# A change to a kernel

A Trainium2 kernel in raw Bass for eight cores. Each change is traced through the code before it is run; then its result is given, and at the end why.

## The inputs

From the reference program:

~~~python
kernel_name = 'mk_hybrid_d1_jaxref_r8_df8f11'
~~~

The reference program's inputs, by name, type and shape, before any split over the cores:

~~~text
L0_attn_a_x: float32 [4, 1024, 128]
L0_attn_a_w_qkv: float32 [128, 384]
L0_attn_a_w_out: float32 [128, 128]
L0_attn_a_b_out: float32 [128]
L0_attn_a_gamma: float32 [128]
L0_attn_a_beta: float32 [128]
L0_attn_b_norm_w: float32 [128]
L0_attn_b_skip_w: float32 [256, 128]
L0_attn_b_in_w: float32 [256, 128]
L0_attn_b_conv_w: float32 [256, 1, 4]
L0_attn_b_conv_b: float32 [256]
L0_attn_b_wd1: float32 [64, 256]
L0_attn_b_wd2: float32 [256, 64]
L0_attn_b_wd2_b: float32 [256]
L0_attn_b_wb: float32 [16, 256]
L0_attn_b_wc: float32 [16, 256]
L0_attn_b_A_log: float32 [256, 16]
L0_attn_b_W_D: float32 [256]
L0_attn_b_out_w: float32 [128, 256]
L0_ffn_w_router: float32 [128, 8]
L0_ffn_fc1_w: float32 [8, 128, 256]
L0_ffn_fc2_w: float32 [8, 128, 128]
L0_ffn_gate_w: float32 [128, 256]
L0_ffn_up_w: float32 [128, 256]
L0_ffn_down_w: float32 [256, 128]
~~~

## The kernel

This version passes the check below. Parts that the changes do not touch are left out, as marked.

~~~python
from contextlib import ExitStack
import concourse.bass as bass
from concourse import mybir
F32 = mybir.dt.float32
F32R = mybir.dt.float32r
BF16 = mybir.dt.bfloat16
ALU = mybir.AluOpType
ACT = mybir.ActivationFunctionType
AX_X = mybir.AxisListType.X
CORES = 8
BATCHES, S, D = 4, 1024, 128
P = 128
TB = S // P
HALF = S // 2
HALVES = S // HALF
CT = HALF // P
H, HD = 16, 8
HG = 4
GROUPS = H // HG
STRIP = P // HG
TERMS = STRIP // HD
E, TOPK, I = 8, 2, 128
NE = E + 2
PARTS = 3
ME, MN, MR, MC = 256, 16, 64, 4
MT = ME // P
UNITS = MN * MT
LOW = MR + 2 * MN
# ... lines 29 to 31 left out
VW = HD + 1
# ... lines 33 to 42 left out
class Tokens:
    def __init__(self, nc, ctx, name):
        sb = lambda n, s: ctx.enter_context(nc.sbuf_tensor(f"{name}_{n}", s, F32))
        sem = lambda n: ctx.enter_context(nc.semaphore(f"{name}_{n}"))
# ... lines 47 to 50 left out
    def take(self, dve, tiles, src):
# ... lines 52 to 58 left out
        dve.tensor_scalar(self.var_eps[:, r], self.moments[:, r, 1], LN_EPS, None, ALU.add).then_inc(self.var_ready, 1)
# ... lines 60 to 68 left out
RING = 3
WARM_START = 8
W_RING = 6
# ... lines 72 to 86 left out
    for (which, half), m in zip(COMPACT, COMPACT_AT):
# ... lines 88 to 95 left out
def attention(nc, k, a, ff):
    with ExitStack() as ctx:
        sb = lambda n, s, d=F32: ctx.enter_context(nc.sbuf_tensor("att_" + n, s, d))
        pb = lambda n, w: ctx.enter_context(nc.psum_tensor("att_" + n, [P, w], F32))
        sem = lambda n: ctx.enter_context(nc.semaphore("att_" + n))
# ... lines 101 to 112 left out
        oT = sb("oT", [P, 2, HALF])
        den, inv_den = sb("den", [P, CT, HG]), sb("inv_den", [P, CT, HG])
        scores = [pb(f"scores{j}", 2 * HALF) for j in range(RING)]
        psO, psM = pb("psO", HALF), pb("psM", HALF)
# ... lines 117 to 119 left out
        projected, high_ready, first_split = sem("projected"), sem("high_ready"), sem("first_split")
# ... lines 121 to 124 left out
        o_copied, o_turned, o_steps, o_done = sem("o_copied"), sem("o_turned"), sem("o_steps"), sem("o_done")
        block = ctx.enter_context(nc.Block())
        ff.psX = ff.psY = psM
# ... lines 128 to 146 left out
        def _(sp):
            for h in range(HALVES):
                src = a["x"][halves[h]].rearrange("(t p) d -> p t d", p=P)
                sp.dma_start(k.x[:, tiles[h][0]:tiles[h][-1] + 1], src).then_inc(k.x_loaded[h], 16)
            sp.wait_ge(weights_loaded, 4 * 16)
            for dst, name in ((k.b_out, "b_out"), (k.gamma, "gamma"), (k.beta, "beta"), (k.before, "before")):
                sp.dma_start(dst[:, :], a[name].broadcast_to([P, a[name].shape[1]])).then_inc(k.consts_loaded, 16)
            k.load_ffn_weights(sp)
            for n, (which, half) in enumerate(COMPACT):
                cols = halves[half]
                for part, ready in enumerate((compact_high, compact_low)):
                    sp.wait_ge(ready, n + 1)
                    for term in STRIP_TERMS[which][part]:
                        sp.dma_start(strip_rows[which][:, term, :, cols], two_terms[:, n, part].bitcast(F32)).then_inc(strips_stored, 16)
                sp.wait_ge(strips_stored, (n + 1) * TERMS * 16)
                first, last = STRIP_GROUPS[n]
                src = strip_rows[which][first * HG:last * HG, :, :, cols].rearrange("(g j) t c s -> (j t c) g s", j=HG)
                sp.dma_start(qk[which][:, first:last, cols].bitcast(F32), src).then_inc(strips_loaded[n], 16)
            k.load_ssm_weights(sp)
        @block.gpsimd
        def _(pool):
# ... lines 168 to 172 left out
            def split_weight(n):
# ... lines 174 to 176 left out
                pool.tensor_tensor(w_low, wide, w_high.bitcast(F32), ALU.subtract).then_inc(k.w_low_ready, 1)
            def spread_parts():
                pool.wait_ge(k.ident_loaded, 16)
                pool.tensor_copy(k.ident_b[:, :], k.ident[:, :]).then_inc(k.spread_ready, 1)
                pool.wait_ge(k.consts_loaded, k.consts_total)
                pool.tensor_copy(k.spread[:, :, :], k.part_rows[:, :].unsqueeze(2).broadcast_to([P, E, P])).then_inc(k.spread_ready, 1)
# ... lines 183 to 188 left out
            over = lambda v: v[:, :].unsqueeze(1).broadcast_to([P, TB, D])
            pool.tensor_tensor(k.xn[:, :, :], xn[:, :, :], over(k.b_out), ALU.add).then_inc(k.xn_kept, 1)
            pool.tensor_tensor(k.x[:, :, :], k.x[:, :, :], over(k.beta), ALU.add).then_inc(k.beta_added, 1)
# ... lines 192 to 196 left out
            for t in range(MC):
                pool.tensor_tensor(k.conv_w[:, t], k.in_w[:, :], k.conv_w[:, t], ALU.mult).then_inc(k.made_ready, 1)
            pool.tensor_tensor(k.w_d_diag[:, :, :], k.ident[:, :].unsqueeze(1).broadcast_to([P, MT, P]),
                               k.w_d[:, :].unsqueeze(2).broadcast_to([P, MT, P]), ALU.mult).then_inc(k.w_d_ready, 1)
            pool.wait_ge(k.exp_a, 1)
            pool.tensor_scalar(k.neg_a[:, :, :], k.neg_a[:, :, :], -1.0, 1.0, ALU.mult, ALU.mult).then_inc(k.neg_a_ready, 1)
# ... lines 203 to 206 left out
        def _(act):
            act.dma_start(k.ident[:, :], a["ident"]).then_inc(k.ident_loaded, 16)
            act.dma_start(k.minus_half[:, :], a["minus_half"]).then_inc(k.half_loaded, 16)
            for dst, name in ((low_rows[:, :], "low_rows"), (w_qk["k"][:, :, :], "w_k"), (w_qk["q"][:, :, :], "w_q"), (w_v[:, :], "w_v")):
                act.dma_start(dst, a[name]).then_inc(weights_loaded, 16)
            def v_out(h):
# ... lines 213 to 215 left out
                act.copy(out, v_place[h].rearrange("p (t h d) -> p t h d", t=CT, d=HD)).then_inc(v_ready, 1)
# ... lines 217 to 222 left out
            def o_out(b):
                act.wait_ge(valued, (b + 1) * TB)
                if b >= 2:
                    act.wait_ge(o_turned, b - 1)
                act.copy(oT[:, b % 2], psO[:, :]).then_inc(o_copied, 1)
            for h in range(HALVES):
                act.wait_ge(xn_turned, h + 1)
                act.copy(xnT[:, halves[h]], scores[0][:, halves[h]]).then_inc(xnT_ready, 1)
            def high_out(n, made):
# ... lines 232 to 234 left out
                act.copy(high[:, n % 2], project_place(n)).then_inc(high_ready, 1)
# ... lines 236 to 239 left out
            for m in range(STEPS + 1):
# ... lines 241 to 251 left out
                if kind == "compact":
                    n = COMPACT.index(tuple(what))
                    act.wait_ge(projected, projected_by(m - 1))
                    act.copy(two_terms[:, n, 0], psM[:, :]).then_inc(compact_high, 1)
# ... lines 256 to 261 left out
        def _(dve):
# ... lines 263 to 274 left out
            def split(n):
                which, g, half = projects[n]
                low = 2 + low_of[which]
                dve.wait_ge(high_ready, n + 1)
                dve.scalar_tensor_tensor(out=qk[which][:, g, halves[half]], in0=high[:, n % 2].bitcast(F32),
                                         scalar=low_rows[:, low:low + 1], in1=project_place(n),
                                         op0=ALU.mult, op1=ALU.add).then_inc(first_split, 1)
            for n in range(len(FIRST)):
                split(n)
            def relu(u):
# ... lines 285 to 287 left out
                dve.tensor_scalar(w[:, u % W_RING], scores[u % RING][:, :].rearrange("p (h q) -> p h q", h=2), SCALE, 0.0,
                                  ALU.mult, ALU.max).then_inc(dve_relu, 1)
            step = Chain(o_steps)
            def normalise(b):
                t = psM[:, :].rearrange("p (t h c) -> p t h c", t=CT, h=HG)
                dve.wait_ge(o_turned, b + 1)
                step.did(dve.tensor_scalar(den[:, :, :], t[:, :, :, HD], KERN_EPS, None, ALU.add))
# ... lines 295 to 299 left out
                dve.tensor_tensor(out, t[:, :, :, 0:HD], inv_den[:, :, :].unsqueeze(3).broadcast_to([P, CT, HG, HD]),
                                  ALU.mult).then_inc(o_done, 1)
            for m in range(STEPS + 1):
# ... lines 303 to 310 left out
                if kind == "compact":
                    n = COMPACT.index(tuple(what))
                    dve.wait_ge(compact_high, n + 1)
                    dve.tensor_tensor(two_terms[:, n, 1], psM[:, :], two_terms[:, n, 0].bitcast(F32), ALU.subtract).then_inc(compact_low, 1)
# ... lines 315 to 319 left out
        def _(pe):
# ... lines 321 to 325 left out
            def project_v(h):
                for j in range(CT):
                    mm = pe.matmul(v_place[h][:, j * P:(j + 1) * P], xnT[:, (h * CT + j) * P:(h * CT + j + 1) * P], w_v[:, :], start=True, stop=True)
                mm.then_inc(v_projected, 1)
            pe.wait_ge(ones_set, 1)
            ones = v_in[:, 0:CT, 0:P]
            for _ in range(WARM_START):
                pe.matmul(psO[:, :], ones[:, 0], ones, start=True, stop=True)
            pe.wait_ge(k.ident_loaded, 16)
            for h in range(HALVES):
                pe.wait_ge(xn_ready, (h + 1) * CT)
                for t in tiles[h]:
                    mm = pe.transpose(scores[0][:, t * P:(t + 1) * P], xn[:, t], k.ident[:, :])
                mm.then_inc(xn_turned, 1)
# ... lines 340 to 345 left out
            def score(m):
# ... lines 347 to 349 left out
                for pair in range(2):
# ... lines 351 to 359 left out
                    for j in range(2):
                        r = slice((2 * pair + j) * STRIP, (2 * pair + j + 1) * STRIP)
                        mm = pe.matmul(scores[u % RING][:, j * HALF:(j + 1) * HALF], qk["k"][r, g, kt * P:(kt + 1) * P],
                                       qk["q"][r, g, halves[half]], start=True, stop=True)
                    mm.then_inc(scored, 1)
            def values(m):
                g, kt, b = m // TB % GROUPS, m % TB, m // TB
                if kt == 0:
                    pe.wait_ge(v_ready, HALVES)
                    if b:
                        pe.wait_ge(o_copied, b)
                wait_relu(pe, 2 * m)
                wait_relu(pe, 2 * m + 1)
                for j in range(HG):
                    mm = pe.matmul(psO[j * STRIP:(j + 1) * STRIP, :], v_in[:, kt, (g * HG + j) * VW:(g * HG + j) * VW + STRIP], w[:, (2 * m + j // 2) % W_RING, j % 2],
                                   start=(kt == 0), stop=(kt == TB - 1))
                mm.then_inc(valued, 1)
            def turn(b):
                pe.wait_ge(o_copied, b + 1)
                for t in range(CT):
                    mm = pe.transpose(psM[:, t * P:(t + 1) * P], oT[:, b % 2, t * P:(t + 1) * P], k.ident[:, :])
                mm.then_inc(o_turned, 1)
# ... lines 382 to 410 left out
ORDER = tuple(range(E, NE)) + tuple(range(E))
SHARED = NE - E
WARM, WARM_LOW = 18, 7
RING_H = 3
# ... lines 415 to 417 left out
class Experts:
    def __init__(self, nc, k, ctx, name, first_tile, chunks, after_attention):
        sb = lambda n, s, d=F32: ctx.enter_context(nc.sbuf_tensor(name + "_" + n, s, d))
        sem = lambda n: ctx.enter_context(nc.semaphore(name + "_" + n))
        self.nc, self.k, self.name, self.first_tile, self.chunks, self.after_attention = nc, k, name, first_tile, chunks, after_attention
        self.in_tokens = Tokens(nc, ctx, name + "_in")
        self.xn = sb("xn", [P, CT, D])
        self.xnT = [sb("xnT_" + n, [P, chunks, HALF], F32R) for n in ("high", "low")]
        self.logit, self.rank, self.taken, self.taken_logit = (sb(n, [P, CT, E]) for n in ("logit", "rank", "taken", "taken_logit"))
        self.above, self.equal = sb("above", [P, CT, E, E]), sb("equal", [P, CT, E, E])
        self.logit_sum = sb("logit_sum", [P, CT])
        self.margin, self.half_tanh, self.share, self.rest = (sb(n, [P, CT, E]) for n in ("margin", "half_tanh", "share", "rest"))
        self.parts, self.partsT = sb("parts", [P, CT, P], BF16), sb("partsT", [P, chunks, HALF], BF16)
# ... lines 431 to 439 left out
        if after_attention:
            self.out_tokens = Tokens(nc, ctx, name + "_out")
            self.headsT, self.y, self.yn = sb("headsT", [P, HALF]), sb("y", [P, CT, D]), sb("yn", [P, CT, D])
# ... lines 443 to 450 left out
    def chunk(self, t, c):
        return t[:, self.first_tile + c * CT:self.first_tile + (c + 1) * CT]
# ... lines 453 to 458 left out
    def add_normed(self, pool, c):
        x, yn = self.chunk(self.k.x, c), self.yn
        pool.wait_ge(self.out_tokens.rstd_ready, c + 1)
        pool.wait_ge(self.scaled_ready, (c + 1) * CT)
        for j, t in enumerate(self.tiles(c)):
            pool.tensor_scalar(yn[:, j], yn[:, j], self.out_tokens.rstd[:, t:t + 1], 1.0, ALU.mult, ALU.mult).then_inc(self.yn_ready, 1)
        pool.wait_ge(self.yn_ready, (c + 1) * CT)
        pool.wait_ge(self.k.beta_added, 1)
        pool.tensor_tensor(x, x, yn[:, :, :], ALU.add).then_inc(self.x_added, 1)
    def heads_out(self, act, c):
        act.wait_ge(self.heads_turned, c + 1)
        act.copy(self.headsT[:, :], self.psX[:, :]).then_inc(self.headsT_ready, 1)
    def xn_out(self, act, c):
        act.wait_ge(self.xn_turned, c + 1)
        act.copy(self.xnT[0][:, c], self.psX[:, :]).then_inc(self.xnT_ready, 1)
# ... lines 474 to 476 left out
    def parts_out(self, act, c):
        act.wait_ge(self.parts_turned, c + 1)
        act.copy(self.partsT[:, c], self.psX[:, 0:HALF // 2].bitcast(BF16)).then_inc(self.partsT_ready, 1)
    def out_sum(self, dve, c):
        dve.wait_ge(self.k.xn_kept, 1)
        dve.wait_ge(self.heads_projected, c + 1)
        dve.tensor_tensor(self.y[:, :, :], self.psY[:, :].rearrange("p (t d) -> p t d", d=D), self.chunk(self.k.xn, c), ALU.add).then_inc(self.y_taken, 1)
# ... lines 484 to 486 left out
    def out_scale(self, dve, c):
# ... lines 488 to 490 left out
        for j, t in enumerate(self.tiles(c)):
            dve.scalar_tensor_tensor(out=self.yn[:, j], in0=self.y[:, j], scalar=self.out_tokens.moments[:, t, 0:1], in1=self.k.gamma[:, :],
                                     op0=ALU.subtract, op1=ALU.mult).then_inc(self.scaled_ready, 1)
# ... lines 494 to 503 left out
    def xn_low(self, dve, c):
        dve.wait_ge(self.xnT_ready, c + 1)
        dve.tensor_tensor(self.xnT[1][:, c], self.psX[:, :], self.xnT[0][:, c].bitcast(F32), ALU.subtract).then_inc(self.xn_low_ready, 1)
    def compare(self, dve, c):
        dve.wait_ge(self.routed, c + 1)
        dve.tensor_copy(self.logit[:, :, :], self.psY[:, 0:CT * E].rearrange("p (t e) -> p t e", e=E)).then_inc(self.logit_taken, 1)
        dve.wait_ge(self.logit_taken, c + 1)
        of = self.logit[:, :, :].unsqueeze(3).broadcast_to([P, CT, E, E])
        other = self.logit[:, :, :].unsqueeze(2).broadcast_to([P, CT, E, E])
        self.step.did(dve.tensor_tensor(self.above[:, :, :, :], other, of, ALU.is_gt))
        self.step.did(dve.tensor_tensor(self.equal[:, :, :, :], other, of, ALU.is_equal))
    def rank_experts(self, dve, c):
        above, equal, step = self.above[:, :, :, :], self.equal[:, :, :, :], self.step
        before = self.k.before[:, :].rearrange("p (a b) -> p a b", a=E).unsqueeze(1).broadcast_to([P, CT, E, E])
        dve.wait_ge(self.k.consts_loaded, self.k.consts_total)
        step.wait(dve)
        step.did(dve.tensor_tensor(equal, equal, before, ALU.mult))
        step.wait(dve)
        step.did(dve.tensor_tensor(above, above, equal, ALU.add))
        step.wait(dve)
        step.did(dve.tensor_reduce(self.rank[:, :, :], above, AX_X, ALU.add))
    def take_experts(self, dve, c):
# ... lines 526 to 529 left out
        step.did(dve.tensor_tensor(self.taken_logit[:, :, :], self.logit[:, :, :], self.taken[:, :, :], ALU.mult))
        step.wait(dve)
        step.did(dve.tensor_reduce(self.logit_sum[:, :], self.taken_logit[:, :, :], AX_X, ALU.add))
        step.wait(dve)
        dve.scalar_tensor_tensor(out=self.margin[:, :, :], in0=self.logit_sum[:, :].unsqueeze(2).broadcast_to([P, CT, E]),
                                 scalar=-0.5, in1=self.logit[:, :, :], op0=ALU.mult, op1=ALU.add).then_inc(self.margin_ready, 1)
    def split_shares(self, dve, c):
# ... lines 537 to 539 left out
        step.did(dve.tensor_scalar(share, self.half_tanh[:, :, :], 0.5, 0.5, ALU.mult, ALU.add))
        step.wait(dve)
        step.did(dve.tensor_tensor(share, share, self.taken[:, :, :], ALU.mult))
# ... lines 543 to 545 left out
        step.did(dve.tensor_copy(parts[:, :, 0:E], share))
        step.wait(dve)
        step.did(dve.tensor_tensor(rest, share, parts[:, :, 0:E], ALU.subtract))
        step.wait(dve)
        step.did(dve.tensor_copy(parts[:, :, E:2 * E], rest))
        step.wait(dve)
        dve.tensor_tensor(parts[:, :, 2 * E:3 * E], rest, parts[:, :, E:2 * E], ALU.subtract).then_inc(self.parts_ready, 1)
    def product(self, pe, out, w, x):
        for n, (i, j) in enumerate(((0, 0), (1, 0), (0, 1))):
            mm = pe.matmul(out, w[i], x[j], start=(n == 0), stop=(n == 2))
        return mm
    def turn_heads(self, pe, c):
        if c:
            pe.wait_ge(self.partsT_ready, c)
        for j, t in enumerate(self.tiles(c)):
            mm = pe.transpose(self.psX[:, j * P:(j + 1) * P], self.k.heads[:, t], self.k.ident[:, :])
        mm.then_inc(self.heads_turned, 1)
    def project_heads(self, pe, c):
# ... lines 564 to 567 left out
        for j in range(CT):
            cols = slice(j * P, (j + 1) * P)
            mm = pe.matmul(self.psY[:, cols], self.headsT[:, cols], self.k.w_out[:, :], start=True, stop=True)
        mm.then_inc(self.heads_projected, 1)
    def turn_xn(self, pe, c):
# ... lines 573 to 576 left out
            pe.wait_ge(self.partsT_ready, c)
        for j in range(CT):
            mm = pe.transpose(self.psX[:, j * P:(j + 1) * P], self.xn[:, j], self.k.ident[:, :])
        mm.then_inc(self.xn_turned, 1)
    def route(self, pe, c):
        pe.wait_ge(self.xn_low_ready, c + 1)
        pe.wait_ge(self.k.w_low_ready, len(self.k.ffn_split))
        if self.after_attention:
            pe.wait_ge(self.y_taken, c + 1)
        for j in range(CT):
            mm = self.product(pe, self.psY[:, j * E:(j + 1) * E], [x[:, c, j * P:(j + 1) * P] for x in self.xnT],
                              [w[:, :] for w in self.k.w_router_parts])
        mm.then_inc(self.routed, 1)
    def turn_parts(self, pe, c):
        pe.wait_ge(self.k.spread_ready, 2)
        pe.wait_ge(self.parts_ready, c + 1)
        pe.wait_ge(self.xn_low_ready, c + 1)
        for j in range(CT):
            mm = pe.transpose(self.psX[:, j * P // 2:(j + 1) * P // 2].bitcast(BF16), self.parts[:, j], self.k.ident_b[:, :])
        mm.then_inc(self.parts_turned, 1)
    def run(self, first_done, out=None, beside=None):
        nc, k, chunks, after_attention = self.nc, self.k, self.chunks, self.after_attention
        with ExitStack() as ctx:
            sb = lambda n, s, d=F32: ctx.enter_context(nc.sbuf_tensor(self.name + "_" + n, s, d))
            pb = lambda n: ctx.enter_context(nc.psum_tensor(self.name + "_" + n, [P, HALF], F32))
            sem = lambda n: ctx.enter_context(nc.semaphore(self.name + "_" + n))
            silu, hidden = sb("silu", [P, 2, HALF]), sb("hidden", [P, RING_H, HALF])
            hidden_high, hidden_low = sb("hidden_high", [P, RING_H, HALF], F32R), sb("hidden_low", [P, RING_H, HALF], F32R)
            oT = sb("oT", [P, HALF])
            psP, psG = [pb("psP0"), pb("psP1")], [pb("psG0"), pb("psG1")]
            psC, psO = pb("psC"), pb("psO")
            self.psX, self.psY = pb("psX"), pb("psY")
            p_ready, g_ready, c_ready = sem("p_ready"), sem("g_ready"), sem("c_ready")
            silu_ready, shared_out, hidden_ready = sem("silu_ready"), sem("shared_out"), sem("hidden_ready")
            high_ready, low_ready, down_done = sem("high_ready"), sem("low_ready"), sem("down_done")
            o_copied, o_turned, o_added = sem("o_copied"), sem("o_turned"), sem("o_added")
            self.o_added = o_added
            block = ctx.enter_context(nc.Block())
            w1, w2 = k.w1_parts, k.w2_parts
            def each_expert(eng, stages, body, stages_first=False):
                for c in range(chunks):
                    for s in range(NE):
                        if not stages_first:
                            body(c, s)
                        if c + 1 < chunks:
                            next_stages(eng, stages, c, s)
                        if stages_first:
                            body(c, s)
            def next_stages(eng, stages, c, s):
# ... lines 626 to 648 stand in the diff
                    self.zero_parts(pool)
# ... lines 650 to 659 stand in the diff
            @block.scalar
            def _(act):
                def gate(c, s):
                    n = c * NE + s
# ... lines 664 to 676 stand in the diff
                        gate(*ahead(c, s, 2))
# ... lines 678 to 687 stand in the diff
                    gate(0, 1)
                else:
                    self.xn_out(act, 0)
                    gate(0, 0)
                    self.tanh(act, 0)
                    gate(0, 1)
                    self.parts_out(act, 0)
                each_expert(act, self.act_stages, body)
            @block.vector
# ... lines 697 to 721 stand in the diff
                else:
                    self.in_stats(dve, 0)
                    self.in_norm(dve, 0)
                    self.xn_low(dve, 0)
                    self.compare(dve, 0)
                    self.rank_experts(dve, 0)
                    self.take_experts(dve, 0)
                    hide(0, 0)
                    self.split_shares(dve, 0)
                hide(0, 1)
                each_expert(dve, self.dve_stages, body, True)
            @block.tensor
            def _(pe):
                pe.wait_ge(k.w_low_ready, len(k.ffn_split))
                pe.wait_ge(k.spread_ready, 2)
                def up(c, s):
                    n, e = c * NE + s, ORDER[s]
                    pe.wait_ge(self.xn_low_ready, c + 1)
                    if n >= 2:
                        pe.wait_ge(hidden_ready, n - 1)
                    x = [half[:, c] for half in self.xnT]
                    self.product(pe, psP[s % 2][:, :], [w[:, e, 0:I] for w in w1], x).then_inc(p_ready, 1)
                    self.product(pe, psG[s % 2][:, :], [w[:, e, I:2 * I] for w in w1], x).then_inc(g_ready, 1)
                def share_out(c, s):
                    if s >= SHARED:
                        m = c * E + s - SHARED
                        pe.wait_ge(self.partsT_ready, c + 1)
                        if m:
                            pe.wait_ge(shared_out, m)
# ... lines 751 to 771 stand in the diff
                def body(c, s):
                    if ahead(c, s, 2):
                        share_out(*ahead(c, s, 2))
                    if ahead(c, s, 3):
                        up(*ahead(c, s, 3))
                    down(c, s)
                    if beside and c == chunks - 1:
                        beside.at(pe, "pe", s)
                    if s == NE - 1:
                        turn_out(c)
                if first_done:
                    up(0, 0)
                    self.turn_heads(pe, 1)
                    up(0, 1)
                    self.project_heads(pe, 1)
                else:
                    warm(WARM)
                    self.turn_xn(pe, 0)
                    warm(WARM_LOW)
                    self.route(pe, 0)
                    up(0, 0)
                    up(0, 1)
                up(0, 2)
                if not first_done:
                    self.turn_parts(pe, 0)
                each_expert(pe, self.pe_stages, body)
SSM_RING, ROWS, PARTS_OUT, LAG = 4, 4, 3, 1
WARM_OWN = 4
BANKS, SPREADS = 3, 3
PAD = 4
SOFT_STEPS = MT + 2
UNITS = [(h, n) for h in range(HALVES) for n in range(MN)]
OWN_AT = [UNITS.index((HALVES - 1, n)) for n in range(MN)]
OWN = OWN_AT[0]
FEED_ON_DVE = {0, 1, 3, 7, 11} | {OWN + n for n in range(MN) if n not in (1, 4, 6, 9, 11, 13)}
FEED_ON_POOL = [i not in FEED_ON_DVE for i in range(len(UNITS))]
FEED_PLACE = [sum(FEED_ON_POOL[v] == FEED_ON_POOL[i] for v in range(i)) for i in range(len(UNITS))]
POOL_FEEDS = [i for i in range(len(UNITS)) if FEED_ON_POOL[i]]
EARLY_FEEDS = sum(i < OWN for i in POOL_FEEDS)
FEEDS_AHEAD = {0: (0, 1), 1: (3,), 6: (7,), 9: (11,), 15: (16,)}
OUT_ON_DVE = MN - 2, MN - 1
OUT_ON_POOL = [n not in OUT_ON_DVE for n in range(MN)]
OUT_PLACE_POOL = [n for n in range(MN) if OUT_ON_POOL[n]]
OUT_PLACE = [sum(OUT_ON_POOL[v] == OUT_ON_POOL[n] for v in range(n)) for n in range(MN)]
EARLY_SPREADS = [i for i in range(OWN) if not FEED_ON_POOL[i]]
OWN_SPREADS = [n for n in range(MN) if not FEED_ON_POOL[OWN + n]]
AT_DECAY = dict(normalise=3, xT_out=5, channels_out=15, low_out=16, magnitude=19, soften=21)
SPREAD_AT = ("first", "first", "turn", "convolve") + ("last",) * (len(EARLY_SPREADS) - 4)
CONVOLVE_AT = 1, 6
AT_UNIT = dict(make_delta=14, feed_own=15, store=10)
class StateSpace:
    BESIDE = dict(take=0, root=1, normalise=1, turn=2, xT_out=3, convolve0=3, convolve1=4,
                  channels0=5, channels1=5, lower=5, low_out=6, raise_z=6, magnitude=7, soften=8, make_delta=8, suffix=9)
    def __init__(self, nc, k, ctx, experts):
        sb = lambda n, s, d=F32: ctx.enter_context(nc.sbuf_tensor("ssm_" + n, s, d))
        sem = lambda n: ctx.enter_context(nc.semaphore("ssm_" + n))
# ... lines 828 to 831 left out
        self.xr, self.xT, self.xs = sb("xr", [P, CT, D]), sb("xT", [P, HALVES, PAD + HALF]), sb("xs", [P, MT, S])
# ... lines 833 to 839 left out
        self.low_done, self.low_ready, self.bc_stored = sem("low_done"), sem("low_ready"), sem("bc_stored")
# ... lines 841 to 845 left out
        self.halves = [slice(h * HALF, (h + 1) * HALF) for h in range(HALVES)]
        self.tiles = [list(range(h * CT, (h + 1) * CT)) for h in range(HALVES)]
        self.rows = [slice(h * CT, (h + 1) * CT) for h in range(HALVES)]
    def take(self, dve, h):
# ... lines 850 to 856 left out
        dve.tensor_scalar(self.squares[:, 0, r], var, LN_EPS, None, ALU.add).then_inc(self.squares_ready, 1)
        dve.tensor_scalar(self.squares[:, 1, r], var, 1.0 + LN_EPS, LN_EPS * LN_EPS, ALU.mult, ALU.add).then_inc(self.squares_ready, 1)
        dve.tensor_scalar(self.neg_mean[:, r], self.moments[:, r, 0], -1.0, None, ALU.mult).then_inc(self.squares_ready, 1)
# ... lines 860 to 870 left out
    def scaled(self, pool, out, t, root):
        return pool.tensor_scalar(out, self.k.x[:, t], self.neg_mean[:, t:t + 1], self.roots[:, root, t:t + 1], ALU.add, ALU.mult)
# ... lines 873 to 878 left out
    def turn(self, pe, h, psT):
        pe.wait_ge(self.xr_ready, (h + 1) * CT)
        for j in range(CT):
            mm = pe.transpose(psT[:, j * P:(j + 1) * P], self.xr[:, j], self.k.ident[:, :])
        mm.then_inc(self.turned, 1)
# ... lines 884 to 886 left out
    def convolve(self, pe, h, e, psC):
# ... lines 888 to 890 left out
        for t in range(MC):
            first = PAD + 1 - MC + t
            mm = pe.matmul(psC[:, :], self.k.conv_w[:, t, e * P:(e + 1) * P], self.xT[:, h, first:first + HALF], start=(t == 0), stop=(t == MC - 1))
        mm.then_inc(self.conv_done, 1)
    def channels_out(self, act, h, e, psC):
        act.wait_ge(self.conv_done, h * MT + e + 1)
        act.activation(self.xs[:, e, self.halves[h]], psC[:, :], ACT.Silu, bias=self.k.conv_b[:, e:e + 1]).then_inc(self.xs_ready, 1)
    def lower(self, pe, h, psL):
        for e in range(MT):
            pe.wait_ge(self.xs_ready, h * MT + e + 1)
            mm = pe.matmul(psL[0:LOW, :], self.k.w_low[:, e], self.xs[:, e, self.halves[h]], start=(e == 0), stop=(e == MT - 1))
        mm.then_inc(self.low_done, 1)
    def low_out(self, act, h, psL):
        act.wait_ge(self.low_done, h + 1)
        act.copy(self.k.low[0:LOW, self.halves[h]], psL[0:LOW, :]).then_inc(self.low_ready, 1)
    def store_bc(self, sp, h):
        sp.wait_ge(self.low_ready, h + 1)
        sp.dma_start(self.k.bc_rows[:, self.halves[h]], self.k.low[MR:LOW, self.halves[h]]).then_inc(self.bc_stored, 16)
        sp.wait_ge(self.bc_stored, (h + 1) * 16)
    def load_b(self, sp, i):
        h, n = UNITS[i]
        row = FEED_PLACE[i] % ROWS
        sp.dma_start(self.b_all[:, row], self.k.bc_rows[n:n + 1, self.halves[h]].broadcast_to([P, HALF])).then_inc(self.b_loaded[row], 16)
    def raise_z(self, pe, h, psZ):
        pe.wait_ge(self.low_ready, h + 1)
# ... lines 916 to 929 left out
    def make_delta(self, dve, h, psZ):
        dve.wait_ge(self.soft_ready, (h + 1) * SOFT_STEPS)
        for e in range(MT):
            dve.scalar_tensor_tensor(out=self.delta[:, e, self.halves[h]], in0=psZ[e][:, :], scalar=0.0, in1=self.soft[:, e],
                                     op0=ALU.max, op1=ALU.add).then_inc(self.delta_ready, 1)
    def add_up(self, dve):
        first = self.halves[0]
        dve.wait_ge(self.suffix_set, 1 + MT)
        for e in range(MT):
            dve.wait_ge(self.delta_ready, e + 1)
            later = self.delta[:, e, first]
            dve.tensor_tensor_scan(self.suffix[:, e, HALF - 2::-1], self.one[:, 0:1].broadcast_to([P, HALF - 1]), later[:, HALF - 1:0:-1],
                                   0.0, ALU.mult, ALU.add).then_inc(self.suffix_ready, 1)
            dve.scalar_tensor_tensor(out=self.dx[:, e, first], in0=self.delta[:, e, first], scalar=self.k.keep[:, 0:1],
                                     in1=self.xs[:, e, first], op0=ALU.mult, op1=ALU.mult).then_inc(self.dx_ready, 1)
    def feed_on_pool(self, pool, i):
        cols, place = self.halves[UNITS[i][0]], FEED_PLACE[i]
# ... lines 947 to 949 left out
        pool.tensor_tensor(self.feed[:, i % SSM_RING], self.dx[:, :, cols], b, ALU.mult).then_inc(self.pool_feed, 1)
    def feed_own(self, dve):
        cols = self.halves[HALVES - 1]
        for e in range(MT):
            dve.wait_ge(self.delta_ready, (HALVES - 1) * MT + e + 1)
            dve.tensor_tensor(self.dx[:, e, cols], self.delta[:, e, cols], self.xs[:, e, cols], ALU.mult).then_inc(self.dx_ready, 1)
    def at(self, eng, name, s):
        ff = self.experts
        psX, psY = ff.psX, ff.psY
        here = [stage for stage in self.BESIDE if self.BESIDE[stage] == s]
        if name == "dve":
            if "take" in here:
# ... lines 962 to 965 left out
                eng.wait_ge(ff.o_added, 1)
                self.take(eng, 0)
            if "make_delta" in here:
                self.make_delta(eng, 0, (psX, psY))
# ... lines 970 to 976 left out
        if name == "pe":
            if "turn" in here:
                eng.wait_ge(ff.partsT_ready, ff.chunks)
                self.turn(eng, 0, psX)
            if "convolve0" in here:
                eng.wait_ge(ff.o_added, 1)
                eng.wait_ge(ff.logit_taken, ff.chunks)
                self.convolve(eng, 0, 0, psY)
            if "convolve1" in here:
                self.convolve(eng, 0, 1, psX)
            if "lower" in here:
                self.lower(eng, 0, psY)
            if "raise_z" in here:
                self.raise_z(eng, 0, (psX, psY))
        if name == "act":
            if "xT_out" in here:
                self.xT_out(eng, 0, psX)
            if "channels0" in here:
                self.channels_out(eng, 0, 0, psY)
            if "channels1" in here:
                self.channels_out(eng, 0, 1, psX)
            if "low_out" in here:
                self.low_out(eng, 0, psY)
            if "magnitude" in here:
                eng.preload_act_table_set("natural_log_exp_and_others")
                self.magnitude(eng, 0, (psX, psY))
            if "soften" in here:
                self.soften(eng, 0)
        if name == "sp":
# ... lines 1006 to 1008 left out
    def run(self):
        nc, k, xs, xT, halves = self.nc, self.k, self.xs, self.xT, self.halves
        delta, dx, feed, suffix = self.delta, self.dx, self.feed, self.suffix
        with ExitStack() as ctx:
            sb = lambda n, s, d=F32: ctx.enter_context(nc.sbuf_tensor("ssm_" + n, s, d))
            pb = lambda n: ctx.enter_context(nc.psum_tensor("ssm_" + n, [P, HALF], F32))
            sem = lambda n: ctx.enter_context(nc.semaphore("ssm_" + n))
            resid, gate = sb("resid", [P, CT, D]), sb("gate", [P, MT, HALF])
# ... lines 1017 to 1019 left out
            part = sb("part", [P, PARTS_OUT, MT, HALF])
            psD, psX = [pb(f"psD{j}") for j in range(BANKS)], [pb(f"psX{j}") for j in range(2 + SPREADS)]
            psT, psC, psL, psZ = psX[0], psX[1:3], psX[1], psX[2:4]
            psY, psB, psOut = psX[0:2], psX[2:], psD
            early_place = [psX[4], psX[3], psX[4], psX[3]] + [psX[4]] * (len(EARLY_SPREADS) - 4)
# ... lines 1025 to 1035 left out
            channels = [slice(e * P, (e + 1) * P) for e in range(MT)]
# ... lines 1037 to 1046 left out
            def feed_on_dve(dve, i):
# ... lines 1048 to 1054 left out
                dve.tensor_tensor(feed[:, i % SSM_RING], dx[:, :, halves[h]], b, ALU.mult).then_inc(dve_feed, 1)
            def wait_out(eng, n):
                eng.wait_ge(pool_out if OUT_ON_POOL[n] else dve_out, OUT_PLACE[n] + 1)
            def part_place(n):
                return part[:, OUT_PLACE[n] % PARTS_OUT] if OUT_ON_POOL[n] else (self.soft[:, :, :], y)[OUT_PLACE[n]]
            def multiply_out(eng, n):
# ... lines 1061 to 1066 left out
                eng.tensor_tensor(part_place(n), state[:, OWN_AT[n] % SSM_RING], c, ALU.mult).then_inc(pool_out if OUT_ON_POOL[n] else dve_out, 1)
            @block.sync
            def _(sp):
                def next_b(place):
                    sp.wait_ge(pool_feed, place - ROWS + 1)
                    self.load_b(sp, POOL_FEEDS[place])
                def load_c(n):
                    if n >= ROWS:
                        wait_out(sp, n - ROWS)
                    sp.dma_start(c_all[:, n % ROWS], k.bc_rows[MN + n:MN + n + 1, halves[own]].broadcast_to([P, HALF])).then_inc(c_loaded[n % ROWS], 16)
                for place in range(ROWS, EARLY_FEEDS):
                    if place == AT_UNIT["store"]:
                        self.store_bc(sp, own)
# ... lines 1080 to 1087 left out
            def _(pool):
# ... lines 1089 to 1091 left out
                pool.tensor_tensor(self.shift[:, r], self.neg_mean[:, r], self.roots[:, 1, r], ALU.mult).then_inc(self.roots_ready, 1)
# ... lines 1093 to 1102 left out
                pool.tensor_tensor(own_x, own_x, resid[:, :, :], ALU.add).then_inc(resid_added, 1)
            @block.scalar
            def _(act):
# ... lines 1106 to 1118 left out
                for j in range(len(UNITS) * MT):
# ... lines 1120 to 1123 left out
                    if j == AT_DECAY["channels_out"]:
                        act.preload_act_table_set("silu_and_others")
                        for e in range(MT):
                            self.channels_out(act, own, e, psC[e])
                        act.preload_act_table_set("natural_log_exp_and_others")
                    if j == AT_DECAY["low_out"]:
                        self.low_out(act, own, psL)
# ... lines 1131 to 1136 left out
                for e in range(MT):
                    act.wait_ge(skip_done, e + 1)
                    act.activation(gate[:, e], psK[e][:, :], ACT.Silu).then_inc(gate_ready, 1)
            @block.vector
            def _(dve):
# ... lines 1142 to 1144 left out
                def shrink(i):
                    n = UNITS[i][1]
                    for e in range(MT):
                        j = i * MT + e
                        dve.wait_ge(decay_ready, j + 1)
                        dve.scalar_tensor_tensor(out=feed[:, i % SSM_RING, e], in0=psD[j % BANKS][:, :], scalar=1.0, in1=feed[:, i % SSM_RING, e],
                                                 op0=ALU.mult, op1=ALU.mult, accum_out=carry[:, n, e:e + 1]).then_inc(walked, 1)
                def scan(i):
                    n = UNITS[i][1]
                    for e in range(MT):
# ... lines 1155 to 1158 left out
                        dve.tensor_tensor_scan(state[:, i % SSM_RING, e], psD[j % BANKS][:, :], feed[:, i % SSM_RING, e],
                                               carry[:, n, e:e + 1], ALU.mult, ALU.add).then_inc(walked, 1)
                self.take(dve, own)
                dve.wait_ge(self.xT_ready, 1)
                dve.tensor_scalar(xT[:, own, 0:PAD], xT[:, 0, HALF:], k.keep[:, 0:1], None, ALU.mult).then_inc(self.halo_ready, 1)
# ... lines 1164 to 1179 left out
                for e in range(MT):
                    dve.wait_ge(gate_ready, e + 1)
                    dve.wait_ge(y_summed, e + 1)
                    dve.tensor_tensor(y[:, e], psY[e][:, :], gate[:, e], ALU.mult).then_inc(y_ready, 1)
                dve.wait_ge(resid_added, 1)
                for e in range(MT):
# ... lines 1186 to 1188 left out
                    dve.tensor_tensor(own_x, own_x, psOut[e][:, :].rearrange("p (t d) -> p t d", d=D), ALU.add).then_inc(out_added, 1)
            @block.tensor
            def _(pe):
                def spread_row(row, h, out):
                    pe.matmul(out[:, :], k.ident[0:LOW, row:row + 1].broadcast_to([LOW, P]), k.low[0:LOW, halves[h]],
# ... lines 1194 to 1212 left out
                pe.wait_ge(self.low_ready, 1)
                early_spreads("first")
                for _ in range(WARM_OWN):
                    pe.matmul(psX[1][:, :], k.ident_b[:, :], k.spread[:, 0:HALF // P], start=True, stop=True)
# ... lines 1217 to 1219 left out
                for e in range(MT):
                    pe.wait_ge(walked, CONVOLVE_AT[e] * MT)
                    self.convolve(pe, own, e, psC[e])
# ... lines 1223 to 1229 left out
                for e in range(MT):
                    pe.matmul(psY[e][:, :], k.w_d_diag[:, e], xs[:, e, halves[own]], start=True, stop=False)
                q = 0
                for n in range(MN):
# ... lines 1234 to 1241 left out
                    for e in range(MT):
                        mm = pe.matmul(psY[e][:, :], k.ident[:, :], part_place(n)[:, e], start=False, stop=(n == MN - 1))
                        if n == MN - 1:
                            mm.then_inc(y_summed, 1)
                    if n != MN - 1:
                        mm.then_inc(summed, 1)
                for e in range(MT):
                    pe.wait_ge(y_ready, e + 1)
                    for j in range(CT):
                        cols = slice(j * P, (j + 1) * P)
                        mm = pe.matmul(psOut[e][:, cols], y[:, e, cols], k.out_w[:, e], start=True, stop=True)
                    mm.then_inc(out_done, 1)
def build_program(nc, a, out):
    with ExitStack() as ctx:
        sb = lambda n, s, d=F32: ctx.enter_context(nc.sbuf_tensor(n, s, d))
        sem = lambda n: ctx.enter_context(nc.semaphore(n))
        k = Names()
        k.x, k.xn, k.heads = (sb(n, [P, TB, D]) for n in ("x", "xn", "heads"))
        k.w_out = sb("w_out", [P, D])
        k.b_out, k.gamma, k.beta = sb("b_out", [P, D]), sb("gamma", [P, D]), sb("beta", [P, D])
        k.ident, k.ident_b = sb("ident", [P, P]), sb("ident_b", [P, P], BF16)
        k.minus_half = sb("minus_half", [P, TB])
        k.before = sb("before", [P, E * E])
# ... lines 1265 to 1282 left out
        k.xn_kept, k.beta_added, k.zeroed, k.stored = sem("xn_kept"), sem("beta_added"), sem("zeroed"), sem("stored")
        k.made_ready, k.exp_a, k.neg_a_ready, k.w_d_ready = sem("made_ready"), sem("exp_a"), sem("neg_a_ready"), sem("w_d_ready")
        def load_weights(early):
            w_router, w1, w2 = (early.enter_context(nc.sbuf_tensor(n, s, F32)) for n, s in (
# ... lines 1287 to 1292 left out
            def load_ffn_weights(sp):
                sp.dma_start(k.part_rows[:, :], a["part_rows"]).then_inc(k.consts_loaded, 16)
                for dst, src in ((k.w_out[:, :], a["w_out"]), (w_router[:, :], a["w_router"]),
# ... lines 1296 to 1300 left out
                    sp.dma_start(dst, src).then_inc(k.ffn_weights_loaded, 16)
            def load_ssm_weights(sp):
                tiles = lambda name: a[name].rearrange("(t p) c -> p t c", p=P)
                sp.wait_ge(k.zeroed, 2)
                for dst, src in ((k.norm_w[:, :], a["norm_w"]), (k.skip_w[:, :], a["skip_w"]), (k.in_w[:, :], a["in_w"]),
# ... lines 1306 to 1310 left out
                    sp.dma_start(dst, src).then_inc(k.ssm_weights_loaded, 16)
# ... lines 1312 to 1365 left out
~~~

## The check

Each version is built for the chip and then run in the instruction-level simulator with its race detector on. The run must end, and the outputs must be finite and agree with the reference within bounds. A version can fail by a data race, a semaphore race, a deadlock, NaN or inf, wrong values, a read of memory that it has not written, or a refusal by the build. The simulator fills memory that was never written with NaN and refuses most reads of bytes that still belong to an earlier tile.

## Change 1, to the kernel above

~~~diff
--- before.py
+++ after.py
@@ -626,23 +626,37 @@
                 for stage in stages:
                     if NEXT[stage] == s:
                         stages[stage](eng, c + 1)
-            def out_place(c):
-                return psG[0] if beside and c == chunks - 1 else self.psY
+            def out_place(c, more):
+                return ((psG[0], psP[0]) if beside and c == chunks - 1 else (self.psY, self.psX))[more]
+            def down_total(c):
+                return (c + 1) * NE + len(parts_of(c, NE - 1)) - 1
+            def parts_of(c, s):
+                if (c, s) == (chunks - 1, NE - 1):
+                    return [(slice(part * HALF // 2, (part + 1) * HALF // 2), part) for part in range(2)]
+                return [(slice(0, HALF), 0)]
             def ahead(c, s, by):
                 n = c * NE + s + by
                 return divmod(n, NE) if n < chunks * NE else None
             if out is not None:
                 @block.sync
                 def _(sp):
-                    for c in range(chunks):
-                        sp.wait_ge(o_added, c + 1)
-                        dst = out[c * HALF:(c + 1) * HALF].rearrange("(t p) d -> p t d", p=P)
-                        sp.dma_start(dst, self.chunk(k.x, c)).then_inc(k.stored, 16)
-                    sp.wait_ge(k.stored, chunks * 16)
+                    stores = [(c, cols, more) for c in range(chunks) for cols, more in parts_of(c, NE - 1)]
+                    for c, cols, more in stores:
+                        sp.wait_ge(o_added, c + 1 + more)
+                        dst = out[c * HALF + cols.start:c * HALF + cols.stop].rearrange("(t p) d -> p t d", p=P)
+                        sp.dma_start(dst, self.chunk(k.x, c)[:, cols.start // P:cols.stop // P]).then_inc(k.stored, 16)
+                    sp.wait_ge(k.stored, len(stores) * 16)
             if beside is not None:
                 @block.sync
                 def _(sp):
                     beside.at(sp, "sp", 0)
+            LAST_LOW_ON_DVE = out is not None
+            def low_out(eng, c, s):
+                n = c * NE + s
+                for cols, more in parts_of(c, s):
+                    eng.wait_ge(high_ready, n + 1 + more)
+                    eng.tensor_tensor(hidden_low[:, n % RING_H, cols], hidden[:, n % RING_H, cols], hidden_high[:, n % RING_H, cols].bitcast(F32),
+                                      ALU.subtract).then_inc(low_ready, 1)
             @block.gpsimd
             def _(pool):
                 if not first_done:
@@ -650,10 +664,8 @@
                     for stage in self.pool_stages:
                         self.pool_stages[stage](pool, 0)
                 def body(c, s):
-                    n = c * NE + s
-                    pool.wait_ge(high_ready, n + 1)
-                    pool.tensor_tensor(hidden_low[:, n % RING_H], hidden[:, n % RING_H], hidden_high[:, n % RING_H].bitcast(F32),
-                                       ALU.subtract).then_inc(low_ready, 1)
+                    if not LAST_LOW_ON_DVE or (c, s) != (chunks - 1, NE - 1):
+                        low_out(pool, c, s)
                     if beside and c == chunks - 1:
                         beside.at(pool, "pool", s)
                 each_expert(pool, self.pool_stages, body)
@@ -664,13 +676,15 @@
                     act.wait_ge(p_ready, n + 1)
                     if n >= 2:
                         act.wait_ge(hidden_ready, n - 1)
-                    act.activation(silu[:, s % 2], psP[s % 2][:, :], ACT.Silu).then_inc(silu_ready, 1)
+                    for cols, _ in parts_of(c, s):
+                        act.activation(silu[:, s % 2, cols], psP[s % 2][:, cols], ACT.Silu).then_inc(silu_ready, 1)
                 def high_out(c, s):
                     n = c * NE + s
-                    act.wait_ge(hidden_ready, n + 1)
                     if n >= RING_H:
                         act.wait_ge(down_done, n - RING_H + 1)
-                    act.copy(hidden_high[:, n % RING_H], hidden[:, n % RING_H]).then_inc(high_ready, 1)
+                    for cols, more in parts_of(c, s):
+                        act.wait_ge(hidden_ready, n + 1 + more)
+                        act.copy(hidden_high[:, n % RING_H, cols], hidden[:, n % RING_H, cols]).then_inc(high_ready, 1)
                 def body(c, s):
                     high_out(c, s)
                     if ahead(c, s, 2):
@@ -678,10 +692,11 @@
                     if beside and c == chunks - 1:
                         beside.at(act, "act", s)
                     if s == NE - 1:
-                        act.wait_ge(down_done, (c + 1) * NE)
                         if c:
                             act.wait_ge(o_turned, c)
-                        act.copy(oT[:, :], psO[:, :]).then_inc(o_copied, 1)
+                        act.wait_ge(down_done, down_total(c))
+                        for cols, _ in parts_of(c, s):
+                            act.copy(oT[:, cols], psO[:, cols]).then_inc(o_copied, 1)
                 if first_done:
                     gate(0, 0)
                     self.heads_out(act, 1)
@@ -697,25 +712,29 @@
             def _(dve):
                 def hide(c, s):
                     n = c * NE + s
-                    dve.wait_ge(silu_ready, n + 1)
-                    if s >= SHARED:
-                        m = c * E + s - SHARED
-                        dve.wait_ge(c_ready, m + 1)
-                        dve.tensor_tensor(silu[:, s % 2], silu[:, s % 2], psC[:, :], ALU.mult).then_inc(shared_out, 1)
-                        dve.wait_ge(shared_out, m + 1)
-                    dve.wait_ge(g_ready, n + 1)
-                    if n >= RING_H:
-                        dve.wait_ge(low_ready, n - RING_H + 1)
-                    dve.tensor_tensor(hidden[:, n % RING_H], silu[:, s % 2], psG[s % 2][:, :], ALU.mult).then_inc(hidden_ready, 1)
+                    for cols, more in parts_of(c, s):
+                        dve.wait_ge(silu_ready, n + 1 + more)
+                        if s >= SHARED:
+                            m = c * E + s - SHARED
+                            dve.wait_ge(c_ready, m + 1)
+                            dve.tensor_tensor(silu[:, s % 2, cols], silu[:, s % 2, cols], psC[:, cols], ALU.mult).then_inc(shared_out, 1)
+                            dve.wait_ge(shared_out, m + 1 + more)
+                        dve.wait_ge(g_ready, n + 1)
+                        if n >= RING_H:
+                            dve.wait_ge(low_ready, n - RING_H + 1)
+                        dve.tensor_tensor(hidden[:, n % RING_H, cols], silu[:, s % 2, cols], psG[s % 2][:, cols], ALU.mult).then_inc(hidden_ready, 1)
                 def body(c, s):
                     if ahead(c, s, 2):
                         hide(*ahead(c, s, 2))
                     if beside and c == chunks - 1:
                         beside.at(dve, "dve", s)
                     if s == NE - 1:
-                        dve.wait_ge(o_turned, c + 1)
-                        dve.tensor_tensor(self.chunk(k.x, c), self.chunk(k.x, c), out_place(c)[:, :].rearrange("p (t d) -> p t d", d=D),
-                                          ALU.add).then_inc(o_added, 1)
+                        if LAST_LOW_ON_DVE and c == chunks - 1:
+                            low_out(dve, c, s)
+                        for cols, more in parts_of(c, s):
+                            x = self.chunk(k.x, c)[:, cols.start // P:cols.stop // P]
+                            dve.wait_ge(o_turned, c + 1 + more)
+                            dve.tensor_tensor(x, x, out_place(c, more)[:, cols].rearrange("p (t d) -> p t d", d=D), ALU.add).then_inc(o_added, 1)
                 dve.wait_ge(k.consts_loaded, k.consts_total)
                 if first_done:
                     hide(0, 0)
@@ -751,21 +770,23 @@
                         pe.matmul(psC[:, :], k.spread[:, ORDER[s]], self.partsT[:, c], start=True, stop=True).then_inc(c_ready, 1)
                 def down(c, s):
                     n, e = c * NE + s, ORDER[s]
-                    pe.wait_ge(high_ready, n + 1)
                     if s == 0 and c:
                         pe.wait_ge(o_copied, c)
-                    pe.matmul(psO[:, :], w2[0][:, e], hidden_high[:, n % RING_H], start=(s == 0), stop=False)
-                    pe.matmul(psO[:, :], w2[1][:, e], hidden_high[:, n % RING_H], start=False, stop=False)
-                    pe.wait_ge(low_ready, n + 1)
-                    pe.matmul(psO[:, :], w2[0][:, e], hidden_low[:, n % RING_H], start=False, stop=(s == NE - 1)).then_inc(down_done, 1)
+                    for cols, more in parts_of(c, s):
+                        pe.wait_ge(high_ready, n + 1 + more)
+                        pe.matmul(psO[:, cols], w2[0][:, e], hidden_high[:, n % RING_H, cols], start=(s == 0), stop=False)
+                        pe.matmul(psO[:, cols], w2[1][:, e], hidden_high[:, n % RING_H, cols], start=False, stop=False)
+                        pe.wait_ge(low_ready, n + 1 + more)
+                        pe.matmul(psO[:, cols], w2[0][:, e], hidden_low[:, n % RING_H, cols], start=False, stop=(s == NE - 1 and cols.stop == HALF)).then_inc(down_done, 1)
                 def turn_out(c):
-                    pe.wait_ge(o_copied, c + 1)
                     pe.wait_ge(self.logit_taken, min(c + 2, chunks))
                     if c:
                         pe.wait_ge(o_added, c)
-                    for j in range(CT):
-                        mm = pe.transpose(out_place(c)[:, j * P:(j + 1) * P], oT[:, j * P:(j + 1) * P], k.ident[:, :])
-                    mm.then_inc(o_turned, 1)
+                    for cols, more in parts_of(c, NE - 1):
+                        pe.wait_ge(o_copied, c + 1 + more)
+                        for j in range(cols.start // P, cols.stop // P):
+                            mm = pe.transpose(out_place(c, more)[:, j * P:(j + 1) * P], oT[:, j * P:(j + 1) * P], k.ident[:, :])
+                        mm.then_inc(o_turned, 1)
                 def warm(products):
                     for _ in range(products):
                         pe.matmul(psC[:, :], k.ident_b[:, :], k.spread[:, 0:HALF // P], start=True, stop=True)
~~~

### Trace

1. Hunks in order.
   - `out_place(c, more)` gains a second bank: `psP[0]` beside the state space, `psX` otherwise. `down_total` and `parts_of` are new. `parts_of` cuts the last expert of the last chunk into columns 0:256 and 256:512.
   - The sync store is issued per part, on `o_added` and `k.stored`.
   - `low_out(eng, c, s)` writes `hidden_low` and increments `low_ready`. `LAST_LOW_ON_DVE = out is not None`.
   - Pool body: skips the last expert's `low_out` when `out` is given.
   - Scalar: gate, `high_out` and the `psO` copy go by parts (`silu_ready`, `high_ready`, `o_copied`).
   - Vector: `hide` by parts, the last `low_out`, and the final add by parts.
   - Tensor: `down` and `turn_out` by parts (`down_done`, `o_turned`).

2. Counts. Take chunks = C and N = 10C, so the last n is N-1. Each split stage adds one extra increment.
   - `silu_ready` ends at N+1. The split `hide` waits for `n + 1 + more` = N, then N+1.
   - `shared_out` ends at 8C+1, and its waits are 8C and 8C+1.
   - `hidden_ready` and `high_ready` waits are N and N+1.
   - `down_total(C-1)` = N + 2 - 1 = N+1, which is exactly what `down` produces. For an earlier chunk it is (c+1)*10 + 1 - 1, as before.
   - `o_copied` waits are C and C+1, and `o_turned` and `o_added` waits likewise.
   - The store waits for `len(stores) * 16` = (C+1)*16. All counts match.

3. Shapes. `cols.start // P:cols.stop // P` gives 0:2 and 2:4 of the four row tiles. `[:, cols]` is 256 columns, which rearranges to t=2, d=128. The DRAM rows are c*512+0..255, then 256..511. All agree. In `tensor_tensor` on DVE, both SBUF inputs start at partition 0, so they share a quadrant.

4. Accumulation in `psO`. Does the split clear anything? For n=N-1, s=9, so `start=(s == 0)` is False. The first matmul of the group at s=0 covered all 512 columns, and every later one adds where the bits are set. The page on PSUM in the Trainium skill states that `last_mm` has no observable effect, so `stop` on only the second half does not change a value. Scalar reads `psO` after `act.wait_ge(down_done, down_total(c))`, hence after both halves.

5. Banks at the end. Can PE write the second half while DVE reads the first in one bank?
   - `out_place(c, 0)` and `out_place(c, 1)` are separate PSUM tensors of 2 KiB, so they lie in different banks.
   - `psP[0]` beside the state space was last read by gate of s=8. The last `o_copied` comes after that on the scalar queue, with completion carried through `silu_ready`, `hide` and later `hidden_ready`.
   - `psG[0]` was read by `hide(…, 8)`, which completes before `high_out` of s=8.
   - `psX` without beside was last read by `parts_out`. `share_out` has PE wait for `partsT_ready`.
   - `psO` is read by scalar only after all downs, while PE writes `psX`/`psY` or `psG`/`psP`. No shared bank.

6. Ring slots for the split. Hidden slot (N-1)%3 was used by n=N-4.
   - DVE waits for `low_ready` N-1-3+1 = N-3, which is the increment of n=N-4, and that low follows the high copy.
   - `high_out` waits for `down_done` N-3 before overwriting.
   - `low_out` waits for `high_ready` ≥ N, and that increment follows the same `down_done` wait, so `hidden_low`'s old slot has been read by PE.

7. `low_ready` in the run with `out`. Who increments it? Pool does for n=0..N-2 (N-1 increments). DVE does for n=N-1, twice. The PE waits in `down` are `low_ready` ≥ n+1+more, which count increments without saying whose. Question: is the DVE increment ordered after Pool's last ones?
   - DVE reaches `low_out(dve, c, s)` in `body(c, 9)`. Its own wait is `high_ready` ≥ N.
   - That is met by scalar's `high_out` of n=N-1, which waits for `hidden_ready` ≥ N and `down_done` ≥ N-3.
   - `down_done` N-3 means down of n=N-4 is done, so Pool lows up to n=N-4 are done.
   - `hide` of n=N-1 waits for `low_ready` ≥ N-3, for the same lows.
   - Its `c_ready` comes from `share_out` of s=9, issued by PE in `body(c, 7)`. That lies after `down(c, 6)` (n=N-4) and before `down(c, 7)`.
   - Its `g_ready` comes from `up` of s=9, issued in `body(c, 6)`, which is earlier still.
   - None of these lines reaches Pool's low of n=N-3 or n=N-2.

8. Following it with C=1 (N=10), and the same offsets with C=2.
   - Pool has done lows 0..6, so `low_ready`=7. Scalar has made highs 7, 8 and 9, the last needing only `down_done` ≥ 7. DVE then sees `high_ready` ≥ 10 and subtracts for n=9, columns 0:256, so `low_ready` becomes 8.
   - PE in `down(0, 7)` waits for `low_ready` ≥ 8 and is let through by DVE's increment, while Pool is still writing `hidden_low[:, 7 % 3]`.
   - The wait of `down(0, 8)` at ≥ 9 can likewise be met by Pool's 8 plus DVE's 1, or by DVE's two on top of Pool's 7.
   - Different increments can meet the same wait, and the reads of `hidden_low` behind it are unprotected.

9. Does another line close this? Pool and DVE are independent queues. Before the change only Pool incremented `low_ready`, so the count stood for its order. After it, DVE's `low_out` has no wait on `low_ready` ≥ N-1. `hide` in `body(c, 7)` is the last DVE wait on that semaphore, at N-3. No printed line restores the order. In the beside run `out` does not choose DVE, provided the driver gives `out` only to the last run; the calls are left out.

10. Remaining places. In the last expert, `silu_ready`, `high_ready`, `down_done`, `o_copied` and `o_turned` each keep a single incrementing engine. The state space's `wait_ge(ff.o_added, 1)` is met by chunk 0 with two chunks. No circular wait appears: DVE's `low_out` needs only scalar's high, which needs DVE's own earlier `hide`.

11. Weighing. Counts, banks and slots hold. The fault is `low_ready` shared by Pool and DVE with no edge from Pool's last two increments to DVE's first. On likely timing Pool finishes earlier and the values come out right. The race detector, however, should object to PE's waits at N-2 and N-1, which DVE's increments can meet. The data race on `hidden_low` is only its consequence, so a semaphore race is forecast first.

Verdict before the run: it fails with a semaphore race (chance of passing: 12 in 100).

### Result

The version failed with a semaphore race.

~~~text
SemaphoreRace: DVE (I-3833) increments semaphore 250:ffn2_low_ready from 9 to 10 and is not ordered after PE (I-4035)'s wait for it >= 8, which can be met by Pool (I-3638) (incremented it to 8) and also by this update: on hardware the wait may pass after either.
~~~

## Trying a fix

Step 9 names it: DVE's `low_out` lacks a wait on `low_ready`. DVE (I-3833) is its increment, 9 to 10; PE (I-4035)'s wait for 8 is `down(0, 7)`; Pool (I-3638) supplies count 8. DVE must first wait for Pool's nine, which also covers `down(0, 8)`.

~~~diff
--- before.py
+++ after.py
@@ -731,4 +731,5 @@
                     if s == NE - 1:
                         if LAST_LOW_ON_DVE and c == chunks - 1:
+                            dve.wait_ge(low_ready, c * NE + s)
                             low_out(dve, c, s)
                         for cols, more in parts_of(c, s):
~~~

The new wait asks for 9, all of Pool's increments, so both DVE increments follow every one that PE's waits for 8 and 9 counted. Its wait for 10 counts DVE's first, and the second follows that in DVE's order. No circle appears: Pool's ninth needs `high_ready` 9, which rests on hides DVE has already issued and on `down_done` 6. What remains is a second fault hidden behind this one, in the split banks or left-out lines. Chance of passing: 90 in 100.

The patched version passed the check.

The run confirms that the added `dve.wait_ge(low_ready, c * NE + s)` ends the reported race and brings neither a deadlock nor wrong values; the patched version was not run on a chip. The patch cures the fault. It gives up an overlap: DVE's last subtraction may no longer start before Pool's ninth, although it reads nothing that Pool writes. The forecast's suspected second fault did not show. No further place to mend shows in the printed lines.

## Why change 1 failed

An increment that a wait did not count is safe when it is ordered after that wait, or after the increments that the wait counted; this is how the race detector treats a wait for at least a count. Before the change Pool alone raised `low_ready`, so its own order gave the second kind of protection. A chip could be harmed: PE could multiply unfinished `hidden_low` bytes. The run reports the missing order, not wrong values.

The trace in hindsight. The forecast was right. Steps 7, 8 and 9 decided it, and they hold. Step 9 left open which run gets `out`; the name `ffn2_low_ready` says that it is the `ffn2` run, and a DVE increment from 9 to 10 shows that this run has one chunk. Step 10's "with two chunks" for the state space rests on left-out calls. Step 11's "On likely timing Pool finishes earlier" was a guess; the order in the message agrees with it. The patched version keeps the split and the last subtraction on DVE, and adds the order that step 9 found missing.

To carry over. When the last trip of a counted stage moves to another engine but keeps its semaphore, check that the new engine's increment is ordered after every earlier wait on that count, or after the increments which that wait counted. Matching totals do not show this.
